# A change to a kernel

A Trainium2 kernel in raw Bass. Each change is traced through the code before it is run; then its result is given, and at the end why.

## The inputs

From the reference program:

~~~python
kernel_name = 'mk_macaron_d1_jaxref_r8_1e8380'
~~~

The reference program's inputs, by name, type and shape:

~~~text
L0_attn_x: float32 [32, 256, 128]
L0_attn_in_w1: float32 [512, 128]
L0_attn_conv_w1: float32 [256, 1, 4]
L0_attn_conv_b1: float32 [256]
L0_attn_xp_w1: float32 [40, 256]
L0_attn_dtp_w1: float32 [256, 8]
L0_attn_dtp_b1: float32 [256]
L0_attn_A_log1: float32 [256, 16]
L0_attn_Dvec1: float32 [256]
L0_attn_out_w1: float32 [128, 256]
L0_attn_in_w2: float32 [512, 128]
L0_attn_conv_w2: float32 [256, 1, 4]
L0_attn_conv_b2: float32 [256]
L0_attn_xp_w2: float32 [40, 256]
L0_attn_dtp_w2: float32 [256, 8]
L0_attn_dtp_b2: float32 [256]
L0_attn_A_log2: float32 [256, 16]
L0_attn_Dvec2: float32 [256]
L0_attn_out_w2: float32 [128, 256]
L0_ffn_gate_w: float32 [8, 128]
L0_ffn_wg: float32 [8, 512, 128]
L0_ffn_wu: float32 [8, 512, 128]
L0_ffn_wd: float32 [8, 128, 512]
~~~

## The kernel

This version passes the check below. Parts that the changes do not touch are left out, as marked.

~~~python
from contextlib import ExitStack
import concourse.bass as bass
from concourse import mybir
ACT = mybir.ActivationFunctionType
ALU = mybir.AluOpType
AX = mybir.AxisListType
F32 = mybir.dt.float32
F32R = mybir.dt.float32r
BF16 = mybir.dt.bfloat16
I32 = mybir.dt.int32
U32 = mybir.dt.uint32
NE = 8
TAPS = 4
# ... lines 14 to 23 stand in the diff
LNEXP = "natural_log_exp_and_others"
def put(heap, item):
    heap.append(item)
    i = len(heap) - 1
    while i and heap[(i - 1) // 2][:2] > item[:2]:
# ... lines 29 to 31 left out
def least(heap):
    top, item = heap[0], heap.pop()
    if heap:
        i, n = 0, len(heap)
        while 2 * i + 1 < n:
# ... lines 37 to 45 left out
class Op:
    def __init__(self, engs, fn, after, behind, ns, pri, table, takes, dma, name, size):
        self.engs, self.fn, self.after, self.behind = engs, fn, after, behind
        self.ns, self.pri, self.table, self.takes = ns, pri, table, takes
        self.dma, self.name = dma, name
        self.size = size
        self.eng = self.value = self.sem = self.seen = self.start = self.end = None
# ... lines 53 to 58 left out
        self.i, self.free, self.last = i, free, []
class Ring:
    def __init__(self, n):
        self.n, self.k, self.slots = n, 0, [[] for _ in range(n)]
    def take(self):
        i = self.k % self.n
        self.k += 1
        s = Slot(i, self.slots[i])
        self.slots[i] = s.last
        return s
class Bank:
    def __init__(self):
        self.bank, self.last, self.open = None, [], 0
# ... lines 72 to 77 left out
class Plan:
# ... lines 79 to 85 left out
    def op(self, eng, fn, after=(), behind=(), ns=200.0, pri=0.0, table=None, takes=None, dma=None, name="", size=0.0):
        engs = (eng,) if isinstance(eng, str) else tuple(eng)
        o = Op(engs, fn, list(after), list(behind), ns, pri, table, takes, dma, name, size)
        self.ops.append(o)
        return o
    def order(self):
# ... lines 92 to 107 left out
        free = {e: 0.0 for e in self.ENGS}
        bank = [(0.0, b, []) for b in self.banks]
# ... lines 110 to 120 left out
        while left:
# ... lines 122 to 205 left out
            for d, wait in o.next:
                d.left -= 1
                d.ready = max(d.ready, o.end + self.LINK.get((e, d.engs[0]), 150.0) if wait else o.end)
# ... lines 209 to 218 left out
    def emit(self, block):
# ... lines 220 to 224 left out
        for o in self.done:
            know = seen[o.eng]
            waits = {}
            for d in sorted(o.after, key=lambda d: -d.end):
                if know.get(d.sem, 0) >= d.value:
                    continue
                waits[d.sem] = max(waits.get(d.sem, 0), d.value)
# ... lines 232 to 235 left out
            if o.dma is not None:
                o.sem, step = o.dma, 16
            elif o.signals:
                o.sem, step = o.eng, 1
            else:
                step = 0
            if step:
                count[o.sem] = count.get(o.sem, 0) + step
                o.value = count[o.sem]
                o.seen = dict(know)
                o.seen[o.sem] = o.value
            queues[o.eng].append((o, waits, step))
        def play(e):
            def run(eng):
                table = None
                for o, waits, step in queues[e]:
                    if e == "act" and o.table not in (None, table):
                        table = o.table
                        eng.preload_act_table_set(table)
                    for s, v in waits.items():
                        eng.wait_ge(self.sems[s], v)
                    ins = o.fn(eng)
                    if DEBUG and ins is not None:
                        o.last_name = ins.ins.name if hasattr(ins, "ins") else ins.name
                    if step:
                        ins.then_inc(self.sems[o.sem], step)
            return run
# ... lines 263 to 266 left out
        block.sync(play("sp"))
def macaron(nc, x, cst, wT, gw, mw, rw, out, F1, F2, U=30.0):
    NB = x.shape[0]
    NT = 2 * NB
    f_ntile = lambda nb: (512 * nb + NE * 127) // 128
# ... lines 272 to 287 left out
    used = [0]
    def sb(name, shape, dt=F32):
        n = 1
        for s in shape[1:]:
# ... lines 292 to 300 stand in the diff
    DG = sb("dg", [128, 2, 2, 128])
    OW = sb("ow", [128, 2, 2, 128])
    AN = sb("an", [128, 2, 2, NS])
    VEC = sb("vec", [128, 2, 2, 2])
    GT = sb("gt", [128, NE])
    ID = sb("id", [128, 128])
# ... lines 307 to 332 stand in the diff
    XS = sb("xs", [128, 2, 2, 128])
    GG = sb("gg", [128, 3, 2, 128])
    RT = sb("rt", [128, 256])
    XR = sb("xr", [128, 2, 2, 128])
    ST = sb("st", [128, 4, 2, 6])
    MV = sb("mv", [128, 4, 2, 2])
    RS = sb("rs", [128, 4, 2, 2])
    LG = sb("lg", [128, 2, 2, NE])
# ... lines 341 to 343 left out
    OH = sb("oh", [128, 1, NE, 16], BF16)
# ... lines 345 to 348 left out
    CAR = sb("car", [128, NC, 5, NE])
    CI = sb("ci", [128, NC, NE], I32)
    NI = 16 * max((b + 3) // 4 for b in F1 + F2)
    IDX = sb("idx", [128, 2, NI])
    RK = sb("rk", [128, 2, NI])
    SLI = sb("sli", [128, 2 * NT], I32)
    PC = sb("pc", [128, NT, 2])
    EI = sb("ei", [1, NX], I32)
    PS = [ctx.enter_context(nc.psum_tensor(f"ps{i}", [128, 512], F32)) for i in (0,)]
    PSB = [ctx.enter_context(nc.psum_tensor(f"psb{i}", [128, 4, 256], F32)) for i in range(2)]
    PSP = [ctx.enter_context(nc.psum_tensor(f"psp{i}", [128, 512], F32)) for i in range(3)]
# ... lines 360 to 365 stand in the diff
    of = out.rearrange("b l d -> (b l) d")
    rows = lambda ap, r, k: ap[128 * r:128 * (r + k), :].rearrange("(k p) d -> p k d", p=128)
    sems = {}
    def sem(name):
        if name not in sems:
            sems[name] = ctx.enter_context(nc.semaphore("s_" + name))
        return name
    for e in Plan.ENGS:
        sem(e)
    P = Plan(sems, list(range(3)), stick=TUNE["stick"])
    op = P.op
# ... lines 377 to 385 stand in the diff
        def tail(self, i=None):
            return self.past[-self.n:]
    def dma(eng_ap_out, eng_ap_in):
        return lambda e: e.dma_start(eng_ap_out, eng_ap_in)
    C0 = Stream("c", 6)
    load = lambda dst, src, after=(), pri=-99.0, size=131072.0: C0.dma(dma(dst, src), after, pri, size)
    stage = [DA[:, :, :, :].rearrange("p a b c -> p (a b c)"), H[:, :, :, :].rearrange("p a b c -> p (a b c)")]
    l_id = load(ID[:, :], cst["ident"])
    l_gt = load(GT[:, :], gw)
# ... lines 395 to 419 stand in the diff
    l_vec = load(VEC[:, :, :, :], mw["vec"], pri=-87)
    l_al = load(AN[:, :, :, :], mw["al"], pri=-87)
    pw = -40.0
    a_exp = op("act", lambda e: e.activation(AN[:, :, :, :], AN[:, :, :, :], ACT.Exp), [l_al], pri=pw, table=LNEXP)
    a_neg = op("dve", lambda e: e.tensor_scalar(AN[:, :, :, :], AN[:, :, :, :], -1.0, None, op0=ALU.mult), [a_exp], pri=pw)
    c_dg = [op("dve", lambda e, d=d, h=h: e.tensor_scalar(DG[:, d, h, :], ID[:, :], VEC[:, d, h, 1:2], None, op0=ALU.mult),
               [l_id, l_vec], pri=pw) for d in range(2) for h in range(2)]
    mfree = [c_tri, c_sel, c_ce, c_mk]
    s_in = stage[1][:, 0:512].rearrange("p (a b) -> p a b", a=2)
# ... lines 429 to 436 stand in the diff
    z_lo = op("dve", lambda e: e.tensor_tensor(ZW[1][:, :, :], s_zw, ZW[0][:, :, :].bitcast(F32), ALU.subtract), [z_hi], pri=pw, ns=602)
    s_dt = XR[:, 0:2, :, :].rearrange("p a b c -> p (a b c)")
    s_dh = YT[:, 0, :]
    dt_done = []
    l_dt = load(s_dt.rearrange("p (a b) -> p a b", a=2), mw["dt"], pri=-85)
    prev = []
    for d in range(2):
        src, dst = s_dt[:, 256 * d:256 * (d + 1)], DTW[:, d, :]
        a = op("act", lambda e, src=src, dst=dst: e.activation(dst, src, ACT.Copy), [l_dt], pri=pw, ns=300)
        b = op("dve", lambda e, src=src, dst=dst: e.tensor_tensor(s_dh, src, dst.bitcast(F32), ALU.subtract), [a, prev], pri=pw)
        b2 = op("dve", lambda e: e.tensor_scalar(s_dh, s_dh, PM[:, 1:2], None, op0=ALU.mult), [b, l_pm], pri=pw)
        c = op("dve", lambda e, dst=dst: e.scalar_tensor_tensor(dst, dst.bitcast(F32), PM[:, 0:1], s_dh, ALU.mult, ALU.add), [b2], pri=pw)
# ... lines 449 to 466 stand in the diff
        fill(c, -97 if c == 0 else -60 + c)
    zero_all = Z0.tail()
    r_ln, r_xn = [Ring(2), Ring(2)], [Ring(1), Ring(NXN - 1)]
    def norm(src, after, pri, r=1):
        s, q = r_xn[r].take(), r_ln[r].take()
        s.i, q.i = s.i + r, q.i + 2 * r
        a = op("dve", lambda e: [e.bn_stats(ST[:, q.i, k, :], src[:, k, :]) for k in range(2)][-1], [after, q.free], pri=pri, ns=400)
        b = op("dve", lambda e: [e.bn_aggr(MV[:, q.i, k, :], ST[:, q.i, k, :]) for k in range(2)][-1], [a], pri=pri, ns=150)
        c = op("pool", lambda e: e.tensor_scalar(RS[:, q.i, :, 0:1], MV[:, q.i, :, 1:2], 1e-5, None, op0=ALU.add), [b, q.free], pri=pri, ns=185)
        d = op("pool", lambda e: e.tensor_tensor(RS[:, q.i, :, 1:2], RS[:, q.i, :, 0:1], PM[:, 2:4].unsqueeze(2), ALU.pow), [c, l_pm], pri=pri, ns=628)
        f = op("dve", lambda e: [e.tensor_scalar(XN[:, s.i, k, :], src[:, k, :], MV[:, q.i, k, 0:1], RS[:, q.i, k, 1:2],
                                                 op0=ALU.subtract, op1=ALU.mult) for k in range(2)][-1], [d, s.free], pri=pri, ns=512)
        q.last += [f]
        return s, f
    r_rt, r_lg, r_oh = Ring(1), Ring(2), Ring(1)
    r_idx, r_dv = [Ring(1), Ring(1)], [Ring(1), Ring(1)]
    r_pt, r_inc = Ring(1), Ring(1)
    st_xn = Stream("sxn", 3)
    class Route:
        def __init__(self, f, c, t0, nb, ci):
            self.f, self.c, self.t0, self.nb, self.ci = f, c, t0, nb, ci
            self.area = area_of[f, c]
            self.col0 = sum(areas[:self.area])
            self.idx = r_idx[f].take()
# ... lines 491 to 496 left out
            self.may_scatter, self.scattered = [], []
        def add(self, b, s, f, pri):
            XNs = XN[:, s.i, :, :]
            gb = self.t0 // 2 + b
            self.xn_stored[b] = st_xn.dma(dma(rows(XND, 2 * gb, 2), XNs), [f, xn_free.get(gb)], pri)
            blk = min(4, self.nb - (b // 4) * 4)
            if b % 4 == 0:
                self.dv, self.idxs, self.dvs = r_dv[self.f].take(), [], []
            lg, j0, f_ = r_lg.take(), 2 * (b % 4), self.f
            g, w = Bank(), r_rt.take()
            t = op("pe", lambda e: [e.matmul(PSP[g.bank][:, 128 * k:128 * (k + 1)], XNs[:, k, :], ID[:, :], is_transpose=True,
                                             start=True, stop=True) for k in range(2)][-1], [f, l_id, w.free, lg.free], takes=g, pri=pri, ns=230, name="rT")
# ... lines 509 to 526 left out
        def rank(self, b0, nb, pri):
            f, ci, ix, dv = self.f, self.ci, self.f, self.dv
            nt, S, c0 = 2 * nb, 16, 4 * b0
# ... lines 530 to 570 left out
        def place(self, pri):
            f, ci, ix, S, cur = self.f, self.ci, self.f, 4 * self.nb, self.cur
            N, PD, EN, BS = CAR[:, ci, cur, :], CAR[:, ci, 2, :], CAR[:, ci, 3, :], CAR[:, ci, 4, :]
# ... lines 574 to 576 left out
            d = op("dve", lambda e: e.tensor_tensor_scan(EN, ONE[:, 0:NE], PD, 0.0, ALU.mult, ALU.add), [c, c_one], pri=pri, ns=80)
            g = op("dve", lambda e: e.tensor_tensor(BS, EN, PD, ALU.subtract), [d], pri=pri, ns=80)
            w = r_inc.take()
            src, last = RK[:, ix, 0:S], [self.idx_w, w.free]
            for k in range(NE):
                t, dst = RA[:, 0:S], INC[:, 64 * (k % 2):64 * (k % 2) + S]
                h = op("dve", lambda e, k=k, t=t: e.tensor_scalar(t, IDX[:, ix, 0:S], float(k), BS[:, k:k + 1], op0=ALU.is_equal, op1=ALU.mult),
                       [g, last], pri=pri, ns=120)
                h2 = op("dve", lambda e, src=src, dst=dst, t=t: e.tensor_tensor(dst, src, t, ALU.add), [h], pri=pri, ns=120)
                src, last = dst, [h2]
            self.slots = op("dve", lambda e, src=src: e.tensor_copy(SLI[:, 2 * self.t0:2 * self.t0 + S], src),
                            [last, [combined.get(self.t0 // 2 + k) for k in range(self.nb)] if f else []], pri=pri, ns=100)
            self.idx.last += [self.slots]
            w.last += [self.slots]
            ej = r_inc.take()
            nj = self.nj
            jv = JV[:, 0:nj]
            src, last = None, [ej.free, l_jv, d]
            for k in range(NE):
                dst = (INC, RA)[k % 2][0:1, 0:nj]
                if k == 0:
                    fn = lambda e, dst=dst: e.tensor_scalar(dst, jv, EN[0:1, 0:1], None, op0=ALU.is_ge)
                else:
                    fn = lambda e, k=k, src=src, dst=dst: e.scalar_tensor_tensor(dst, jv, EN[0:1, k:k + 1], src, ALU.is_ge, ALU.add)
                h = op("dve", fn, [last], pri=pri, ns=120)
                src, last = dst, [h]
            self.eid = op("dve", lambda e: e.tensor_scalar(EI[:, self.col0:self.col0 + nj], src, 7.0, None, op0=ALU.min), [last, self.may_scatter], pri=pri, ns=100)
            ej.last += [self.eid]
    def copy(e, dst, src):
        return e.activation(dst, src, ACT.Copy) if e.engine == mybir.EngineType.Activation else e.tensor_copy(dst, src)
    r_xs = Ring(2)
    ld_xs = Stream("lxs", 2)
    xn_free = {}
    def scatter(R, b, p):
        s = r_xs.take()
        gb = R.t0 // 2 + b
        ld = ld_xs.dma(dma(XS[:, s.i, :, :], rows(XND, 2 * gb, 2)), [R.xn_stored[b], s.free, R.slots], p)
        xn_free[gb] = ld
        last = []
        for k in range(2):
            for j in range(2):
# ... lines 618 to 627 stand in the diff
    stored = {(f, c): [] for f in range(2) for c in range(len((F1, F2)[f]))}
    class Experts:
        def __init__(self, R):
            self.R, self.stored = R, stored[R.f, R.c]
        def tile(self, j, pri, mode):
            R = self.R
            T0, nj, YD = R.col0, R.nj, YSD[R.f, R.c]
            if j % 2 == 0:
                self.xl = r_xl.take()
                k = min(2, nj - j)
                self.ld = ld_xl.dma(dma(XL[:, self.xl.i, 0:k, :], rows(XSD[R.area], j, k)), [R.scattered, zero[R.area], self.xl.free], pri - 1.0)
                self.yo = r_yo.take()
# ... lines 640 to 647 stand in the diff
                while len(regs) < NREG:
                    regs.append(e.alloc_register(f"expert{len(regs)}"))
                i = e.matmul(PSP[g.bank][:, 0:128], src, ID[:, :], is_transpose=True, start=True, stop=True)
                e.reg_load(regs[rg.i], ecol)
# ... lines 652 to 674 stand in the diff
                mode.opens.append(c0)
# ... lines 676 to 698 stand in the diff
            self.ys.append(w)
            if j % 2 == 1 or j == nj - 1:
                k = j % 2 + 1
                o = st_yo.dma(dma(rows(YD, j + 1 - k, k), YO[:, yo.i, 0:k, :]), [self.ys], pri)
                yo.last += [o]
                self.stored.append(o)
        @property
# ... lines 706 to 712 stand in the diff
    ld_x = Stream("lx", NXI)
    def gather(R, b, E, dst, free, srcd, xafter, pri):
        x_s = r_xi.take()
        gb = R.t0 // 2 + b
# ... lines 717 to 719 left out
        ld = ld_x.dma(dma(XI[:, x_s.i, :, :], rows(srcd, 2 * gb, 2)), [xafter, x_s.free], pri)
        got = []
        for k in range(2):
            s = r_g.take()
            gs = []
            for j in range(2):
                col = 2 * (R.t0 + 2 * b + k) + j
                gs.append(op("pool", lambda e, s=s, j=j, col=col: e.indirect_dma_start(
                    out=GG[:, s.i, j, :], out_offset=None, in_=YSD[R.f, R.c], in_offset=bass.IndirectOffsetOnAxis(ap=SLI[:, col:col + 1], axis=0)),
                    [E.ready, R.slots, s.free], ns=1038, pri=pri, dma=sem(f"ga{s.i}"), size=65536.0))
            t = R.t0 + 2 * b + k
            a = op("dve", lambda e, s=s, t=t, k=k: e.scalar_tensor_tensor(
                XI[:, x_s.i, k, :], GG[:, s.i, 0, :], PC[:, t, 0:1], XI[:, x_s.i, k, :], ALU.mult, ALU.add), [gs, ld, R.pc_w], pri=pri, ns=260)
            o = op("dve", lambda e, s=s, t=t, k=k: e.scalar_tensor_tensor(
                dst[:, k, :], GG[:, s.i, 1, :], PC[:, t, 1:2], XI[:, x_s.i, k, :], ALU.mult, ALU.add), [a, free], pri=pri, ns=260)
# ... lines 735 to 738 left out
        x_s.last += got
        combined[gb] = got
        return got
    class Window:
# ... lines 743 to 749 stand in the diff
    def mamba(u, d, xn, xn_w, xr, xr_w):
        W = windows[u]
        f0 = U * (u - TUNE["f0"])
        g, xt = Bank(), r_xt.take()
        per = FL if d else ID
        def trans(e):
            for k in range(2):
# ... lines 757 to 776 stand in the diff
                     [u0, l_vec], behind=[W.opens], pri=W.pri - U, ns=400, table=SILU) for h in range(2)]
        else:
            u0 = None
            uw = [op("act", lambda e, h=h: e.activation(Uu[:, h, :], PSP[g1.bank][:, 256 * h:256 * (h + 1)], ACT.Silu, bias=VEC[:, d, h, 0:1]),
                     [m1, us.free, l_vec], behind=[W.opens], pri=W.pri - U, ns=350, table=SILU) for h in range(2)]
        g1.last += [u0] if u0 else uw
        g2, sz = Bank(), r_sz.take()
# ... lines 784 to 790 stand in the diff
        if TUNE["copyz"]:
            z0 = op(("act", "dve"), lambda e: copy(e, szv, PSP[g2.bank][:, :]), [m2, sz.free], pri=f0, ns=480)
            zw = op("act", lambda e: e.activation(szv, szv, ACT.Silu), [z0], behind=[W.opens], pri=W.pri - U, ns=520, table=SILU)
        else:
            z0 = None
            zw = op("act", lambda e: e.activation(szv, PSP[g2.bank][:, :], ACT.Silu),
                    [m2, sz.free], behind=[W.opens], pri=W.pri - U, ns=480, table=SILU)
        g2.last += [z0 or zw]
        xt.last += [m1, m2]
        W.ops += uw + [zw]
        W.opens += [u0 or m1, z0 or m2]
        fp = U * (u - TUNE["fp"])
        g3, ss = Bank(), r_ss.take()
        S = SS[ss.i]
        def xdbl(e):
            for h in range(2):
# ... lines 807 to 815 stand in the diff
        tmp = DU[:, du.i, :, :].rearrange("p a b -> p (a b)")
        dlv = DL[:, dl.i, :, :].rearrange("p a b -> p (a b)")
        e1 = op("act", lambda e: e.activation(tmp, PSP[g4.bank][:, :], ACT.Abs), [m4, du.free], pri=fp, ns=480)
        e2 = op("act", lambda e: e.activation(tmp, tmp, ACT.Exp, scale=-1.0), [e1], pri=fp, ns=520, table=LNEXP)
        e3 = op("act", lambda e: e.activation(tmp, tmp, ACT.Ln, bias=1.0), [e2], pri=fp, ns=520, table=LNEXP)
        e4 = op("dve", lambda e: e.scalar_tensor_tensor(dlv, PSP[g4.bank][:, :], 0.0, tmp, ALU.max, ALU.add), [e3, dl.free], pri=fp, ns=663)
        g4.last += [e4]
        e5 = op("pool", lambda e: e.tensor_tensor(tmp, dlv, Uu[:, :, :].rearrange("p a b -> p (a b)"), ALU.mult), [e4], pri=fp, ns=1225)
        yb = r_y.take()
        m5 = op("pe", lambda e: [e.matmul(PY[:, 256 * k + 128 * h:256 * k + 128 * (h + 1)], Uu[:, h, 128 * k:128 * (k + 1)], DG[:, d, h, :],
                                          start=k == 0 and h == 0, stop=False, skip_group_check=True) for k in range(2) for h in range(2)][-1],
                [uw, c_dg, yb.free], pri=U * u, ns=900)
        us.last += [m3, e5, m5]
        exps, sums, bw, cw, dls, dus = [], [], [], [], [], []
# ... lines 830 to 847 stand in the diff
                                                              start=True, stop=True) for j in range(4)][-1], [s2, c_sel, bscan[0]], pri=pq[0] - TUNE["bc"] * U, ns=440)
            bw.append(mb)
            gate = [mb, e5, bscan[1]]
            mls = []
            for hf, dst in ((0, oth), (1, raw)):
                ml = op("dve", lambda e, raw=raw, dst=dst, hf=hf: e.tensor_tensor(
                    dst[:, :, :], raw[:, :, :], DU[:, du.i, hf, :].unsqueeze(1).to_broadcast([128, 4, 256]), ALU.mult), gate + mls, pri=pq[0] + (0.01 * hf - TUNE["ml"]) * U, ns=1135)
                mls.append(ml)
            dus.append(mls)
            bscan[:] = []
            for hf, src in ((0, oth), (1, raw)):
                da, hs = r_da.take(), r_h.take()
                p = pq[hf]
                ex = [op("act", lambda e, da=da, j=j, hf=hf, n0=n0: e.activation(
                    DA[:, da.i, j, 1:256], DL[:, dl.i, hf, 1:256], ACT.Exp, scale=AN[:, d, hf, n0 + j:n0 + j + 1]),
                    [e4, da.free, a_neg, z_da], pri=p - TUNE["ex"] * U, ns=400, table=LNEXP) for j in range(4)]
                exps.append(ex)
                sc = op("dve", lambda e, src=src, da=da, hs=hs: e.tensor_tensor_scan(
                    H[:, hs.i, :, :].rearrange("p a b -> p (a b)"), DA[:, da.i, :, :].rearrange("p a b -> p (a b)"),
                    src[:, :, :].rearrange("p a b -> p (a b)"), 0.0, ALU.mult, ALU.add), [mls[hf], ex, hs.free], pri=p - TUNE["ml"] * U, ns=1135)
                da.last += [sc]
                bscan.append(sc)
                hc = op("pool", lambda e, hs=hs, cb=cb: e.tensor_tensor(H[:, hs.i, :, :], H[:, hs.i, :, :], CB[:, cb.i, :, :], ALU.mult),
                        [sc, cw], pri=p, ns=2303)
                cb.last.append(hc)
                yt = op("pe", lambda e, hs=hs, hf=hf, end=n0 == NS - 4: [e.matmul(
                    PY[:, 256 * k + 128 * hf:256 * k + 128 * (hf + 1)], H[:, hs.i, j, 128 * k:128 * (k + 1)], ID[:, :], is_transpose=True,
                    start=False, stop=end, skip_group_check=True) for k in range(2) for j in range(4)][-1], [hc], behind=[m5], pri=p - TUNE["yt"] * U, ns=870)
                hs.last += [yt]
                sums.append(yt)
                dls.append(ex)
        ss.last += bw + [m4]
        dl.last += [dls, e5]
        du.last += [dus]
        pe_ = U * (u + 1 - TUNE["pe"])
        sy = SZ[:, sz.i, :, :]
        yg = op("dve", lambda e: e.tensor_tensor(sy.rearrange("p a b -> p (a b)"), PY[:, :], sy.rearrange("p a b -> p (a b)"), ALU.mult),
                [sums, m5, zw], pri=pe_, ns=602)
        yb.last += [yg]
        g6, yts = Bank(), r_yt.take()
        t6 = op("pe", lambda e: [e.matmul(PSP[g6.bank][:, 256 * h + 128 * k:256 * h + 128 * (k + 1)], sy[:, k, 128 * h:128 * (h + 1)], ID[:, :],
                                          is_transpose=True, start=True, stop=True) for h in range(2) for k in range(2)][-1], [yg, yts.free], takes=g6, pri=pe_, ns=440, name="yT")
# ... lines 890 to 906 left out
    R = {(f, c): None for f in range(2) for c in range(len(chunks[f]))}
    E = {}
    st_x2, st_o = Stream("sx2", 3), Stream("so", 2)
# ... lines 910 to 918 left out
    def ffn1_add(c, b, pri):
        r = chunk(0, c)
        s = r_xi.take()
        ld = ld_x.dma(dma(XI[:, s.i, :, :], rows(xf, r.t0 + 2 * b, 2)), [s.free], pri - 3)
# ... lines 923 to 936 left out
    ahead = min(len(F1), 1 + TUNE["ahead"])
# ... lines 938 to 958 left out
    for c in range(1, len(F1)):
        lo, hi = opens[c], 2 * beg1[c] - 2
# ... lines 961 to 994 left out
    def window_tiles(w):
        W, n = windows[w], len(fill[w])
        for i, (f, c, j) in enumerate(fill[w]):
            E[f, c].tile(j, W.pri - U * TUNE["g0"] + U * TUNE["g1"] * (i + 0.5) / n, W)
    for w in range(2 * NB):
        at(w - 1.5, window_tiles, w)
    box = {}
    def front(b, pri):
        c = max(c for c in range(len(F1)) if beg1[c] <= b)
        xr = r_xr.take()
        XRv = XR[:, xr.i, :, :]
        got = gather(R[0, c], b - beg1[c], E[0, c], XRv, [xr.free, dt_done], xf, [], pri)
# ... lines 1007 to 1013 left out
    def after(b, pri):
# ... lines 1015 to 1017 left out
        x2_st[b] = st_x2.dma(dma(rows(X2D, 2 * b, 2), XRv), w7, pri)
# ... lines 1019 to 1021 left out
    for b in range(NB):
        at(2 * b - TUNE["pg"], front, b, U * (2 * b - TUNE["pg"]))
        at(2 * b - 0.9, unit, b, 0)
        at(2 * b + 0.1, unit, b, 1)
        at(2 * b + 2.05, after, b, U * (2 * b + 2 + TUNE["af"]))
    c = len(F2) - 1
    end = 2 * NB
    for b in range(F2[c]):
        at(end + 2.1, lambda b: scatter(R[1, c], b, U * end + 5), b)
    for i, (k, j) in enumerate(rest):
        at(end + 2.2, lambda k, j, i: E[1, k].tile(j, U * end - 30 + 0.1 * i, None), k, j, i)
    for j in range(nt2[c]):
        at(end + 2.3, lambda j: E[1, c].tile(j, U * end + 10 + j, None), j)
    for b in range(F2[c]):
# ... lines 1036 to 1042 stand in the diff
        DEBUG.append(P)
        if "plan" in DEBUG:
            return
    with nc.Block() as block:
        P.emit(block)
    ctx.close()
DEBUG = []
def host_arrays(inputs):
    import numpy as np
    g = lambda n: np.asarray(inputs[n], dtype=np.float32)
    a = {}
    a["x"] = np.ascontiguousarray(g("L0_attn_x"))
    wg, wu, wd = g("L0_ffn_wg"), g("L0_ffn_wu"), g("L0_ffn_wd")
    a["w_gu"] = np.ascontiguousarray(np.stack([wg, wu], 1).transpose(3, 0, 1, 2))
    a["w_wd"] = np.ascontiguousarray(wd.reshape(NE, 128, 4, 128).transpose(3, 0, 2, 1))
    a["w_gt"] = np.ascontiguousarray(g("L0_ffn_gate_w").T)
    inx, inz, cw, xp, dt, ow, vec, al = [], [], [], [], [], [], [], []
    for s in "12":
        w = g("L0_attn_in_w" + s)
        inx.append(w[:256].T)
        inz.append(w[256:].T)
# ... lines 1064 to 1077 stand in the diff
        al.append(g("L0_attn_A_log" + s).reshape(2, 128, NS).transpose(1, 0, 2))
    for n, v in (("inx", inx), ("inz", inz), ("cw", cw), ("xp", xp), ("dt", dt), ("ow", ow), ("vec", vec), ("al", al)):
        a["m_" + n] = np.ascontiguousarray(np.stack(v, 1))
    f = np.float32
    a["c_ident"] = np.eye(128, dtype=f)
# ... lines 1083 to 1092 stand in the diff
    cc.append(m.reshape(128, NE * 16))
# ... lines 1094 to 1101 stand in the diff
def program(nc, aps, out, F1, F2, **kw):
    pick = lambda p: {k[2:]: v for k, v in aps.items() if k.startswith(p)}
    w = pick("w_")
    macaron(nc, aps["x"], pick("c_"), w, w["gt"], pick("m_"), None, out, F1, F2, **kw)
CH1 = [4, 4, 8, 16]
CH2 = [16, 8, 4, 4]
def kernel(**inputs):
# ... lines 1109 to 1112 left out
    aps = {n: nc.dram_tensor(f"in_{n}", a.shape, F32, kind="ExternalInput").ap() for n, a in arrays.items()}
    out = nc.dram_tensor("out_0_dram", arrays["x"].shape, F32, kind="ExternalOutput").ap()
# ... lines 1115 to 1117 left out
~~~

## The check

Each version is built for the chip and then run in the instruction-level simulator with its race detector on. The run must end, and the outputs must be finite and agree with the reference within bounds. A version can fail by a data race, a semaphore race, a deadlock, NaN or inf, wrong values, a read of memory that it has not written, or a refusal by the build. The simulator fills memory that was never written with NaN and refuses most reads of bytes that still belong to an earlier tile.

## Change 1, to the kernel above

~~~diff
--- before.py
+++ after.py
@@ -14,10 +14,12 @@
 NS = 16
 NQ = 8
 WINQ = 4
-NPARK = 6
+NPARK = 8
 NREG = 8
+NGW = 3
+NCB = 4
 TUNE = dict(f0=0.9, early=1, fp=0.5, up0=0.45, up1=0.075, g0=1.0, g1=0.9, stick=2.0, copyz=1,
-            bc=0.15, cv=0.1, ex=0.1, yt=0.1, ml=0.0, pe=0.0, pg=1.6, ahead=2, split=0.45, cap1=5, cap2=5, rate=9.0, outs=0.8, af=0.2)
+            bc=0.15, gw=0.2, cv=0.1, ex=0.1, yt=0.1, ml=0.0, pe=0.0, pg=1.6, ahead=2, split=0.45, cap1=5, cap2=5, rate=9.0, outs=0.8, af=0.2)
 NXI = 4
 NXN = 3
 SILU = "silu_and_others"
@@ -292,9 +294,9 @@
             n *= s
         used[0] += n * (2 if dt == BF16 else 4)
         return ctx.enter_context(nc.sbuf_tensor(name, shape, dt))
-    GU = [sb(f"gu{i}", [128, NE, 512], F32R) for i in range(4)]
+    GW = [sb(f"gw{i}", [128, NGW, 512]) for i in range(2)]
     WD = sb("wd", [128, NE, 4, 128])
-    WC = sb("wc", [128, 2, TAPS, 256])
+    WC = [sb(f"wc{i}", [128, 2, TAPS, 256], F32R) for i in range(2)]
     ZW = [sb(f"zw{i}", [128, 2, 256], F32R) for i in range(2)]
     XPW = sb("xpw", [128, 2, 2, 128])
     DTW = sb("dtw", [128, 2, 256], F32R)
@@ -307,26 +309,26 @@
     FL = sb("fl", [128, 128])
     TRI = sb("tri", [128, 128], BF16)
     ONE = sb("one", [128, 128], BF16)
-    SEL = sb("sel", [128, 32], F32R)
+    SEL = sb("sel", [128, 16], F32R)
     CE = sb("ce", [128, NE, 16], BF16)
     MK = sb("mk", [128, 128], BF16)
     JV = sb("jv", [1, 80])
     PM = sb("pm", [128, 4])
     DA = sb("da", [128, 4, 4, 256])
     H = sb("h", [128, 3, 4, 256])
-    CB = sb("cb", [128, 2, 4, 256])
+    CB = sb("cb", [128, NCB, 4, 256])
+    CS = sb("cs", [128, 2, 256])
+    ZR = sb("zr", [128, 8, 128])
     Uu = sb("u", [128, 2, 256])
     DL = sb("dl", [128, 2, 2, 256])
     DU = sb("du", [128, 2, 2, 256])
     SZ = sb("sz", [128, 2, 2, 256])
     SS = [sb(f"ss{i}", [128, 256], F32R) for i in range(2)]
-    XT = sb("xt", [128, 260])
-    XH = [sb("xth", [128, 256], F32R), sb("xtl", [128, 256], F32R)]
+    XH = [sb("xth", [128, 260], F32R), sb("xtl", [128, 260], F32R)]
     YT = sb("yt", [128, 2, 256])
     PG = sb("pg", [128, NPARK, 512])
-    PX = [sb("pxh", [128, NPARK, 128], F32R), sb("pxl", [128, NPARK, 128], F32R)]
+    PX = sb("px", [128, NPARK, 128])
     XL = sb("xl", [128, 2, 2, 128])
-    HT = sb("ht", [128, 2, 4, 128])
     YO = sb("yo", [128, 2, 2, 128])
     XI = sb("xi", [128, NXI, 2, 128])
     XN = sb("xn", [128, NXN, 2, 128])
@@ -360,6 +362,7 @@
     PY = PS[0]
     dr = lambda name, rows: nc.dram_tensor(name, (rows, 128), F32, kind="Internal").ap()
     XND, X2D = dr("xn_d", 256 * NB), dr("x2_d", 256 * NB)
+    CD = nc.dram_tensor("c_d", (2 * NB, 16, 256), F32, kind="Internal").ap()
     XSD = [dr(f"xs{i}_d", 128 * n) for i, n in enumerate(areas)]
     YSD = {(f, c): dr(f"ys{f}_{c}_d", 128 * n) for f in range(2) for c, n in enumerate((nt1, nt2)[f])}
     xf = x.rearrange("b l d -> (b l) d")
@@ -377,9 +380,9 @@
     class Stream:
         def __init__(self, name, n):
             self.name, self.n, self.k, self.past = name, n, 0, []
-        def dma(self, fn, after=(), pri=0.0, size=131072.0):
+        def dma(self, fn, after=(), pri=0.0, size=131072.0, ns=475.0):
             d = self.past[-self.n] if len(self.past) >= self.n else None
-            o = op("sp", fn, [after, d], ns=475.0, pri=pri, dma=sem(f"{self.name}{self.k % self.n}"), name=self.name, size=size)
+            o = op("sp", fn, [after, d], ns=ns, pri=pri, dma=sem(f"{self.name}{self.k % self.n}"), name=self.name, size=size)
             self.past.append(o)
             self.k += 1
             return o
@@ -395,25 +398,12 @@
     l_fl = load(FL[:, :], cst["flip"])
     l_jv = load(JV[:, :], cst["jv"])
     l_pm = load(PM[:, :], cst["pm"])
-    k_cc = load(stage[1][:, 0:416], cst["cc"])
+    k_cc = load(stage[1][:, 0:400], cst["cc"])
     cc = lambda dst, a, b: op("pool", lambda e: e.tensor_copy(dst, stage[1][:, a:b]), [k_cc], pri=-98)
-    c_tri, c_sel = cc(TRI[:, :], 0, 128), cc(SEL[:, :], 128, 160)
-    c_ce, c_mk = cc(CE[:, :, :].rearrange("p a b -> p (a b)"), 160, 288), cc(MK[:, :], 288, 416)
+    c_tri, c_sel = cc(TRI[:, :], 0, 128), cc(SEL[:, :], 128, 144)
+    c_ce, c_mk = cc(CE[:, :, :].rearrange("p a b -> p (a b)"), 144, 272), cc(MK[:, :], 272, 400)
     c_one = op("pool", lambda e: e.memset(ONE[:, :], 1.0), pri=-99)
-    z_src = op("pool", lambda e: e.memset(CB[:, :, :, :], 0.0), pri=-99, ns=2000)
-    gstage = Ring(4)
-    gu_done = {}
-    for i in range(NE):
-        s = gstage.take()
-        st = stage[0][:, 1024 * s.i:1024 * (s.i + 1)]
-        ld = load(st.rearrange("p (a b) -> p a b", a=2), wT["gu"][:, i, :, :], [s.free], pri=-95, size=524288.0)
-        for g in range(2):
-            src = st[:, 512 * g:512 * (g + 1)]
-            hi = op("act", lambda e, src=src, g=g, i=i: e.activation(GU[2 * g][:, i, :], src, ACT.Copy), [ld], pri=-90 + i, ns=520)
-            lo = op("dve", lambda e, src=src, g=g, i=i: e.tensor_tensor(
-                GU[2 * g + 1][:, i, :], src, GU[2 * g][:, i, :].bitcast(F32), ALU.subtract), [hi], pri=-90 + i, ns=602)
-            gu_done[i, g] = lo
-            s.last += [hi, lo]
+    z_src = op("pool", lambda e: e.memset(ZR[:, :, :], 0.0), pri=-99, ns=900)
     l_wd = load(WD[:, :, :, :], wT["wd"], pri=-88, size=2097152.0)
     l_xp = load(XPW[:, :, :, :], mw["xp"], pri=-87)
     l_ow = load(OW[:, :, :, :], mw["ow"], pri=-87)
@@ -429,8 +419,15 @@
     l_in = load(s_in, mw["inx"], [mfree], pri=-86)
     s_cw = stage[1][:, 512:2560].rearrange("p (a b c) -> p a b c", a=2, b=TAPS)
     l_cw = load(s_cw, mw["cw"], [mfree], pri=-86)
-    c_wc = [op("pool", lambda e, d=d, k=k: e.tensor_tensor(WC[:, d, k, :], s_in[:, d, :], s_cw[:, d, k, :], ALU.mult),
-               [l_in, l_cw], pri=pw, ns=700) for d in range(2) for k in range(TAPS)]
+    c_wc = []
+    for d in range(2):
+        s_wc = stage[0][:, 1024 * d:1024 * (d + 1)].rearrange("p (a b) -> p a b", a=TAPS)
+        p = [op("pool", lambda e, d=d, k=k, s_wc=s_wc: e.tensor_tensor(s_wc[:, k, :], s_in[:, d, :], s_cw[:, d, k, :], ALU.mult),
+                [l_in, l_cw], pri=pw, ns=700) for k in range(TAPS)]
+        hi = op("act", lambda e, d=d, s_wc=s_wc: e.activation(WC[0][:, d, :, :], s_wc, ACT.Copy), [p], pri=pw, ns=940)
+        lo = op("dve", lambda e, d=d, s_wc=s_wc: e.tensor_tensor(WC[1][:, d, :, :], s_wc, WC[0][:, d, :, :].bitcast(F32), ALU.subtract),
+                [hi], pri=pw, ns=1135)
+        c_wc += [hi, lo]
     s_zw = stage[1][:, 2560:3072].rearrange("p (a b) -> p a b", a=2)
     l_zw = load(s_zw, mw["inz"], pri=-86)
     z_hi = op("act", lambda e: e.activation(ZW[0][:, :, :], s_zw, ACT.Copy), [l_zw], pri=pw, ns=520)
@@ -449,18 +446,17 @@
         prev = [c]
         dt_done.append(c)
     o_s = [op("dve", lambda e, i=i: e.memset(SS[i][96:128, :].bitcast(F32), 1.0), pri=pw) for i in range(2)]
-    z_xt = op("dve", lambda e: e.memset(XT[:, 0:3], 0.0), pri=pw)
-    stage_done = [gu_done[i, g] for i in range(NE) for g in range(2)] + c_wc + [z_hi, z_lo]
+    z_xt = [op("dve", lambda e, i=i: e.memset(XH[i][:, 0:3].bitcast(F32), 0.0), pri=pw) for i in range(2)]
+    stage_done = c_wc + [z_hi, z_lo]
     z_da = op("dve", lambda e: e.memset(DA[:, :, :, 0:1], 0.0), [stage_done], pri=pw)
     Z0 = Stream("z", 4)
-    zs = CB[:, :, :, :].rearrange("p a b c -> p (a b c)").rearrange("p (k d) -> p k d", d=128)
     zero = {}
     def fill(c, pri):
         r0, r1 = 0, areas[c]
         o = []
         while r0 < r1:
-            k = min(16, r1 - r0)
-            o.append(Z0.dma(dma(rows(XSD[c], r0, k), zs[:, 0:k, :]), [z_src], pri, 65536.0 * k))
+            k = min(8, r1 - r0)
+            o.append(Z0.dma(dma(rows(XSD[c], r0, k), ZR[:, 0:k, :]), [z_src], pri, 65536.0 * k))
             r0 += k
         zero[c] = Z0.tail()
     for c in range(len(areas)):
@@ -618,10 +614,12 @@
                 col = 2 * (R.t0 + 2 * b + k) + j
                 last.append(op("pool", lambda e, k=k, col=col: e.indirect_dma_start(
                     out=XSD[R.area], out_offset=bass.IndirectOffsetOnAxis(ap=SLI[:, col:col + 1], axis=0), in_=XS[:, s.i, k, :], in_offset=None),
-                    [ld, R.slots, R.may_scatter], ns=1038, pri=p, dma=sem(f"sc{s.i}"), size=65536.0))
+                    [ld, R.slots, R.may_scatter, zero[R.area]], ns=1038, pri=p, dma=sem(f"sc{s.i}"), size=65536.0))
         s.last += last
         R.scattered += last[-1:]
-    r_xl, r_pk, r_ht, r_yo = Ring(2), Ring(NPARK), Ring(2), Ring(2)
+    r_xl, r_pk, r_yo = Ring(2), Ring(NPARK), Ring(2)
+    r_gw, ld_gw = [Ring(NGW), Ring(NGW)], [Stream("lg", NGW), Stream("lu", NGW)]
+    spregs = []
     r_reg = Ring(NREG)
     regs = []
     ld_xl, st_yo = Stream("lxl", 2), Stream("syo", 2)
@@ -640,8 +638,7 @@
                 self.ys = []
             xl, yo, s = self.xl, self.yo, r_pk.take()
             g = Bank()
-            h, l = PX[0][:, s.i, :], PX[1][:, s.i, :]
-            gate, src = PG[:, s.i, :], XL[:, xl.i, j % 2, :]
+            x, gate, src = PX[:, s.i, :], PG[:, s.i, :], XL[:, xl.i, j % 2, :]
             ecol = EI[0:1, T0 + j:T0 + j + 1]
             rg = r_reg.take()
             def first(e):
@@ -652,23 +649,32 @@
                 return i
             t = op("pe", first, [self.ld, l_id, s.free, R.eid, rg.free], takes=g, pri=pri, ns=110, name="xT")
             xl.last += [t]
-            a = op("act", lambda e: e.activation(h, PSP[g.bank][:, 0:128], ACT.Copy), [t, s.free], pri=pri, ns=160)
-            b = op("dve", lambda e: e.tensor_tensor(l, PSP[g.bank][:, 0:128], h.bitcast(F32), ALU.subtract), [a, s.free], pri=pri, ns=200)
-            g.last += [b]
-            def three(bank, w):
+            a = op(("act", "dve"), lambda e: copy(e, x, PSP[g.bank][:, 0:128]), [t, s.free], pri=pri, ns=160)
+            g.last += [a]
+            def weights(n, pri):
+                w = r_gw[n].take()
                 def run(e):
-                    r = e.snap(regs[rg.i], min_val=0, max_val=NE - 1)
-                    for n, (p, q) in enumerate(((h, w), (h, w + 1), (l, w))):
-                        i = e.matmul(PSP[bank.bank][:, :], p, GU[q][:, bass.ds(r, 1), :], start=n == 0, stop=n == 2)
+                    while len(spregs) < 2:
+                        spregs.append(e.alloc_register(f"row{len(spregs)}"))
+                    e.reg_load(spregs[n], ecol)
+                    r = e.snap(spregs[n], min_val=0, max_val=NE - 1)
+                    return e.dma_start(GW[n][:, w.i, :].unsqueeze(1), wT["gu"][:, bass.ds(r, 1), n, :])
+                return w, ld_gw[n].dma(run, [R.eid, w.free], pri, 262144.0, 870.0)
+            def product(bank, n, w):
+                def run(e):
+                    for k in range(4):
+                        i = e.matmul(PSP[bank.bank][:, 128 * k:128 * (k + 1)], GW[n][:, w.i, 128 * k:128 * (k + 1)], x, start=True, stop=True)
                     return i
                 return run
             g2 = Bank()
-            m = op("pe", three(g2, 0), [a, b, R.eid, gu_all], takes=g2, pri=pri, ns=700, name="gate")
+            w0, l0 = weights(0, pri - TUNE["gw"] * U)
+            m = op("pe", product(g2, 0, w0), [a, l0], takes=g2, pri=pri, ns=870, name="gate")
+            w0.last += [m]
             if mode is None:
                 c = op("act", lambda e: e.activation(gate, PSP[g2.bank][:, :], ACT.Silu), [m, s.free], pri=pri, ns=480, table=SILU)
                 g2.last += [c]
             else:
-                c0 = op("act", lambda e: e.activation(gate, PSP[g2.bank][:, :], ACT.Copy), [m, s.free], pri=pri, ns=480)
+                c0 = op(("act", "dve"), lambda e: copy(e, gate, PSP[g2.bank][:, :]), [m, s.free], pri=pri, ns=480)
                 g2.last += [c0]
                 c = op("act", lambda e: e.activation(gate, gate, ACT.Silu), [c0], behind=[mode.opens], pri=mode.pri - U, ns=520, table=SILU)
                 mode.ops.append(c)
@@ -676,23 +682,19 @@
                 pri = mode.pri + (TUNE["up0"] + mode.n * TUNE["up1"]) * U
                 mode.n += 1
             g3 = Bank()
-            m2 = op("pe", three(g3, 2), [a, b, R.eid, gu_all], behind=[c], takes=g3, pri=pri, ns=700, name="up")
+            w1, l1 = weights(1, pri - TUNE["gw"] * U)
+            m2 = op("pe", product(g3, 1, w1), [a, l1], behind=[c], takes=g3, pri=pri, ns=870, name="up")
+            w1.last += [m2]
             d = op("dve", lambda e: e.tensor_tensor(gate, PSP[g3.bank][:, :], gate, ALU.mult), [c, m2], pri=pri, ns=602)
             g3.last += [d]
-            g4, ht = Bank(), r_ht.take()
-            t2 = op("pe", lambda e: [e.matmul(PSP[g4.bank][:, 128 * k:128 * (k + 1)], gate[:, 128 * k:128 * (k + 1)], ID[:, :],
-                                              is_transpose=True, start=True, stop=True) for k in range(4)][-1], [d, ht.free], takes=g4, pri=pri, ns=440, name="hT")
-            s.last += [t2]
-            v = op(("act", "dve"), lambda e: copy(e, HT[:, ht.i, :, :].rearrange("p a b -> p (a b)"), PSP[g4.bank][:, :]), [t2, ht.free], pri=pri, ns=480)
-            g4.last += [v]
             g5 = Bank()
             def down(e):
                 r = e.snap(regs[rg.i], min_val=0, max_val=NE - 1)
                 for k in range(4):
-                    i = e.matmul(PSP[g5.bank][:, 0:128], HT[:, ht.i, k, :], WD[:, bass.ds(r, 1), k, :], start=k == 0, stop=k == 3)
+                    i = e.matmul(PSP[g5.bank][:, 0:128], gate[:, 128 * k:128 * (k + 1)], WD[:, bass.ds(r, 1), k, :], start=k == 0, stop=k == 3)
                 return i
-            m3 = op("pe", down, [v, R.eid, l_wd, yo.free], takes=g5, pri=pri, ns=900, name="down")
-            ht.last += [m3]
+            m3 = op("pe", down, [d, R.eid, l_wd, yo.free], takes=g5, pri=pri, ns=870, name="down")
+            s.last += [m3]
             rg.last += [m3]
             w = op(("act", "dve"), lambda e: copy(e, YO[:, yo.i, j % 2, :], PSP[g5.bank][:, 0:128]), [m3, yo.free], pri=pri, ns=160)
             g5.last += [w]
@@ -706,7 +708,6 @@
         def ready(self):
             assert len(self.stored) == (self.R.nj + 1) // 2
             return self.stored[-2:]
-    gu_all = [gu_done[i, g] for i in range(NE) for g in range(2)]
     r_g = Ring(3)
     combined = {}
     r_xi = Ring(NXI)
@@ -743,7 +744,8 @@
         def __init__(self, pri):
             self.pri, self.ops, self.opens, self.n = pri, [], [], 0
     windows = [Window(U * (u - 0.5)) for u in range(2 * NB + 1)]
-    r_da, r_h, r_cb, r_y = Ring(4), Ring(3), Ring(2), Ring(1)
+    r_da, r_h, r_cb, r_y, r_cs = Ring(4), Ring(3), Ring(NCB), Ring(1), Ring(2)
+    st_c, ld_c = Stream("sc", 2), Stream("lc", NCB)
     bpair, bscan = [0], [None, None]
     r_u, r_ss, r_dl, r_du, r_sz, r_xt, r_yt = Ring(1), Ring(2), Ring(2), Ring(2), Ring(2), Ring(1), Ring(1)
     hist = []
@@ -757,20 +759,20 @@
                 i = e.matmul(PSP[g.bank][:, 128 * k:128 * (k + 1)], xn[:, 1 - k if d else k, :], per[:, :], is_transpose=True, start=True, stop=True)
             return i
         t = op("pe", trans, [xn_w, l_id, l_fl, xt.free], takes=g, pri=f0, ns=220, name="mT")
-        x0 = op("act", lambda e: e.activation(XT[:, 3:259], PSP[g.bank][:, 0:256], ACT.Copy), [t, xt.free, z_xt], pri=f0, ns=270)
-        x1 = op("act", lambda e: e.activation(XH[0][:, :], PSP[g.bank][:, 0:256], ACT.Copy), [t, xt.free], pri=f0, ns=270)
-        x2 = op("dve", lambda e: e.tensor_tensor(XH[1][:, :], PSP[g.bank][:, 0:256], XH[0][:, :].bitcast(F32), ALU.subtract), [x1, xt.free], pri=f0, ns=330)
-        g.last += [x0, x2]
+        x1 = op("act", lambda e: e.activation(XH[0][:, 3:259], PSP[g.bank][:, 0:256], ACT.Copy), [t, xt.free], pri=f0, ns=270)
+        x2 = op("dve", lambda e: e.tensor_tensor(XH[1][:, 3:259], PSP[g.bank][:, 0:256], XH[0][:, 3:259].bitcast(F32), ALU.subtract), [x1, xt.free], pri=f0, ns=330)
+        g.last += [x2]
         g1 = Bank()
         def conv(e):
             for h in range(2):
                 for k in range(TAPS):
-                    i = e.matmul(PSP[g1.bank][:, 256 * h:256 * (h + 1)], WC[:, d, k, 128 * h:128 * (h + 1)], XT[:, k:k + 256],
-                                 start=k == 0, stop=k == TAPS - 1)
+                    for n, (a, b) in enumerate(((0, 0), (0, 1), (1, 0))):
+                        i = e.matmul(PSP[g1.bank][:, 256 * h:256 * (h + 1)], WC[a][:, d, k, 128 * h:128 * (h + 1)], XH[b][:, k:k + 256],
+                                     start=k == 0 and n == 0, stop=k == TAPS - 1 and n == 2)
             return i
         early = hist[-1]["exps"][max(TUNE["early"], 0)] if hist else []
         us = r_u.take()
-        m1 = op("pe", conv, [x0, c_wc, us.free], behind=[early if TUNE["early"] >= 0 else None], takes=g1, pri=f0, ns=3450, name="conv")
+        m1 = op("pe", conv, [x1, x2, z_xt, c_wc, us.free], behind=[early if TUNE["early"] >= 0 else None], takes=g1, pri=f0, ns=2600, name="conv")
         if TUNE["copyz"]:
             u0 = op("act", lambda e: e.activation(Uu[:, :, :].rearrange("p a b -> p (a b)"), PSP[g1.bank][:, :], ACT.Copy), [m1, us.free], pri=f0, ns=480)
             uw = [op("act", lambda e, h=h: e.activation(Uu[:, h, :], Uu[:, h, :], ACT.Silu, bias=VEC[:, d, h, 0:1]),
@@ -784,7 +786,7 @@
         def zmm(e):
             for k in range(2):
                 for n, (a, b) in enumerate(((0, 0), (0, 1), (1, 0))):
-                    i = e.matmul(PSP[g2.bank][:, 256 * k:256 * (k + 1)], XH[a][:, 128 * k:128 * (k + 1)], ZW[b][:, d, :], start=n == 0, stop=n == 2)
+                    i = e.matmul(PSP[g2.bank][:, 256 * k:256 * (k + 1)], XH[a][:, 3 + 128 * k:3 + 128 * (k + 1)], ZW[b][:, d, :], start=n == 0, stop=n == 2)
             return i
         m2 = op("pe", zmm, [x1, x2, z_lo, sz.free], behind=[m1], takes=g2, pri=f0, ns=700, name="z")
         szv = SZ[:, sz.i, :, :].rearrange("p a b -> p (a b)")
@@ -807,9 +809,13 @@
                 i = e.matmul(PSP[g3.bank][:, 0:256], XPW[:, d, h, :], Uu[:, h, :], start=h == 0, stop=h == 1)
             return i
         m3 = op("pe", xdbl, [uw, l_xp, ss.free, o_s], takes=g3, pri=fp, ns=870, name="xdbl")
-        s1 = op("act", lambda e: e.activation(S[0:104, :], PSP[g3.bank][0:104, 0:256], ACT.Copy), [m3, ss.free, o_s], pri=fp, ns=270)
-        s2 = op("dve", lambda e: e.tensor_tensor(S[64:104, :], PSP[g3.bank][64:104, 0:256], S[64:104, :].bitcast(F32), ALU.subtract), [s1], pri=fp, ns=340)
-        g3.last += [s2]
+        s1 = op("act", lambda e: e.activation(S[0:88, :], PSP[g3.bank][0:88, 0:256], ACT.Copy), [m3, ss.free, o_s], pri=fp, ns=270)
+        cs = r_cs.take()
+        s3 = op("act", lambda e: copy(e, CS[32:48, cs.i, :], PSP[g3.bank][32:48, 0:256]), [m3, cs.free], pri=fp, ns=270)
+        s2 = op("dve", lambda e: e.tensor_tensor(S[64:88, :], PSP[g3.bank][64:88, 0:256], S[64:88, :].bitcast(F32), ALU.subtract), [s1, s3], pri=fp, ns=340)
+        s4 = st_c.dma(dma(CD[u], CS[32:48, cs.i, :]), [s3], fp, 16384.0)
+        cs.last += [s4]
+        g3.last += [s2, s3]
         g4, dl, du = Bank(), r_dl.take(), r_du.take()
         m4 = op("pe", lambda e: [e.matmul(PSP[g4.bank][:, 256 * h:256 * (h + 1)], DTW[:, d, 128 * h:128 * (h + 1)], S[:, :], start=True, stop=True)
                                  for h in range(2)][-1], [s2, dt_done, du.free, dl.free], takes=g4, pri=fp, ns=230, name="dt")
@@ -830,18 +836,9 @@
         for q4 in range(NS // 4):
             n0 = 4 * q4
             pq = [U * (u + (2 * q4 + 1 + h) / NQ) for h in range(2)]
-            cb, cw = r_cb.take(), []
-            for k in range(2):
-                gc = Bank()
-                mc = op("pe", lambda e, gc=gc, k=k, n0=n0: [e.matmul(
-                    PSP[gc.bank][:, 256 * j:256 * (j + 1)], SEL[:, 16 + n0 + 2 * k + j:17 + n0 + 2 * k + j].to_broadcast([128, 128]), S[:, :],
-                    start=True, stop=True) for j in range(2)][-1], [s2, c_sel, cb.free, zero_all], takes=gc, pri=pq[0] - TUNE["bc"] * U, ns=220, name="C")
-                vc = op("act", lambda e, gc=gc, k=k, cb=cb: e.activation(
-                    CB[:, cb.i, 2 * k:2 * k + 2, :].rearrange("p a b -> p (a b)"), PSP[gc.bank][:, :], ACT.Copy), [mc, cb.free, zero_all],
-                    pri=pq[0] - TUNE["cv"] * U, ns=480)
-                gc.last += [vc]
-                cw.append(vc)
-                ss.last.append(mc)
+            cb = r_cb.take()
+            cw = ld_c.dma(dma(CB[:, cb.i, :, :], CD[u, n0:n0 + 4, :].unsqueeze(0).to_broadcast([128, 4, 256])),
+                          [s4, cb.free], pq[0] - TUNE["cv"] * U, 524288.0)
             raw, oth = PSB[bpair[0] % 2], PSB[(bpair[0] + 1) % 2]
             bpair[0] += 1
             mb = op("pe", lambda e, raw=raw, n0=n0: [e.matmul(raw[:, j, :], SEL[:, n0 + j:n0 + j + 1].to_broadcast([128, 128]), S[:, :],
@@ -1036,7 +1033,7 @@
         at(end + 4, ffn2_out, c, b, U * (end + 2))
     for t, _, fn, args in sorted(agenda, key=lambda a: a[:2]):
         fn(*args)
-    op("sp", lambda e: e.nop(), [st_o.tail(), st_x2.tail(), st_xn.tail(), st_yo.tail(), zero_all, C0.tail()], pri=1e9, name="end")
+    op("sp", lambda e: e.nop(), [st_o.tail(), st_c.tail(), st_x2.tail(), st_xn.tail(), st_yo.tail(), zero_all, C0.tail()], pri=1e9, name="end")
     P.order()
     if DEBUG:
         print("sbuf", used[0], "busy", {k: round(v / 1000, 1) for k, v in P.busy.items()}, "ops", len(P.done))
@@ -1064,14 +1061,14 @@
         cw.append(np.broadcast_to(g("L0_attn_conv_w" + s)[:, 0, :].T[None], (128, TAPS, 256)))
         q = g("L0_attn_xp_w" + s)
         m = np.zeros((128, 256), np.float32)
-        m[0:40] = q
-        m[40:48] = q[0:8]
-        m[64:104] = q
+        m[0:24] = m[64:88] = q[0:24]
+        m[24:32] = q[0:8]
+        m[32:48] = q[24:40]
         xp.append(m.T.reshape(2, 128, 128).transpose(1, 0, 2))
         r = np.zeros((128, 256), np.float32)
         t = g("L0_attn_dtp_w" + s).T
-        r[0:8] = r[40:48] = r[64:72] = t
-        r[104] = r[105] = g("L0_attn_dtp_b" + s)
+        r[0:8] = r[24:32] = r[64:72] = t
+        r[96] = r[97] = g("L0_attn_dtp_b" + s)
         dt.append(r)
         ow.append(g("L0_attn_out_w" + s).T.reshape(2, 128, 128).transpose(1, 0, 2))
         vec.append(np.stack([g("L0_attn_conv_b" + s), g("L0_attn_Dvec" + s)], -1).reshape(2, 128, 2).transpose(1, 0, 2))
@@ -1083,10 +1080,9 @@
     a["c_flip"] = np.ascontiguousarray(np.eye(128, dtype=f)[::-1])
     t = np.arange(128)
     tri = -(t[:, None] >= t[None, :]).astype(f)
-    sel = np.zeros((128, 32), f)
+    sel = np.zeros((128, 16), f)
     for n in range(16):
         sel[8 + n, n] = sel[72 + n, n] = 1
-        sel[24 + n, 16 + n] = sel[88 + n, 16 + n] = 1
     cc = [tri, sel, np.broadcast_to(np.arange(NE, dtype=f)[None, :, None], (128, NE, 16)).reshape(128, -1)]
     m = np.ones((128, NE, 16), f)
     m[:, :, 0] = 0
@@ -1094,8 +1090,8 @@
     a["c_cc"] = np.ascontiguousarray(np.concatenate(cc, 1))
     a["c_jv"] = (128 * np.arange(80, dtype=f))[None]
     pm = np.zeros((128, 4), f)
-    pm[0:8, 0] = pm[64:72, 0] = pm[104, 0] = 1
-    pm[40:48, 1] = pm[105, 1] = 1
+    pm[0:8, 0] = pm[64:72, 0] = pm[96, 0] = 1
+    pm[24:32, 1] = pm[97, 1] = 1
     pm[:, 2:4] = -0.5
     a["c_pm"] = pm
     return a
~~~

### Trace

1. The diff, in order.
   - Constants: NPARK becomes 8, NGW=3, NCB=4, and `gw` enters TUNE.
   - SBUF: GU (4 tiles), XT and HT leave. GW, CS and ZR arrive. WC becomes two F32R tiles, SEL has 16 columns, CB has 4 slots, XH has 260 columns, and PX is one plain tile.
   - DRAM `c_d` [2*NB,16,256] arrives, and `Stream.dma` gains `ns`.
   - Constants staging: `cc` is 400 wide; zero source is ZR; WC hi/lo is staged in DA.
   - `z_xt` clears XH columns 0:3; fills go 8 tiles at a time.
   - Scatter also waits on `zero[R.area]`.
   - Experts: dynamic weight loads into GW, transposed products, no hT step.
   - Mamba: conv uses three F32R products; x_dbl rows are repacked; C goes through CS, `c_d` and a broadcast load to CB, with streams `"sc"` and `"lc"`.
   - Host: xp, dt, sel and pm rows are renumbered.

2. Space per partition. GU removes 65536 bytes, XT 1040, HT 4096, PX 2048 and SEL 64. Additions are GW 12288, WC 8192, CB 8192, CS 2048, ZR 4096, PG 4096 and XH 32. The sum falls by 33840 bytes, so space closes.

3. Expert products. GW chunk k is [d, f 128] as lhsT and `x` is [d, token] as rhs, so the output is [f, token] in columns 128k. `down` takes `gate[:, 128k:128(k+1)]` as lhsT [f, token] against `WD[f, r, k, d]`, giving [token, d]. The host's `transpose(3, 0, 2, 1)` supplies that layout. The orientation is right without hT. Each product has K=128 and writes one 2 KiB bank, with each 128-column group single-shot.

4. GW slots. Tiles 0, 1, 2 use slots 0, 1, 2; tile 3 reuses slot 0 with `w.free` = the matmul of tile 0. The load waits on `R.eid`, and the product waits on `l0`. SP's own registers are reloaded right before each DMA on the same queue. The `s.last += [m3]` line holds gate and x until the down product. This closes.

5. Conv. XH columns 0:3 come from `z_xt` and 3:259 from x1 and x2. Tap 3 reads 3:259, so column 259 is never read. `m1` waits on x1, x2, z_xt and c_wc. `start` is set only at k=0, n=0 for each half; half 1 starts after half 0 has finished in that bank, so clearing its bits loses no open sum. `zmm` reads from 3, which is correct.

6. Staging. `s_wc` for d=0 is DA words 0:1024 and for d=1 1024:2048. `z_da` waits on `stage_done`, which holds c_wc, and each exps op waits on `z_da`. The constant slices 0:128, 128:144, 144:272 and 272:400 match the host concatenation. ZR, 8 tiles wide, is written by `z_src` before each fill.

7. Row map of x_dbl. The host sets rows 0:24 and 64:88 to q[0:24], 24:32 to q[0:8] and 32:48 to C. SEL picks rows 8+n and 72+n, which are B high and B low. DTW uses 0:8, 24:32, 64:72 and bias rows 96, 97. PM agrees: masks at 0:8, 64:72, 96 and 24:32, 97. Rows 24:32 of S hold the high part of dt and meet the low part of DTW, so the algebra holds.

8. Who writes each partition of S? `o_s` is `memset(SS[i][96:128, :]...)`, giving 96 to 127. `s1` is `activation(S[0:88, :], ...)`, giving 0 to 87. `s2` rewrites 64 to 87. Before the change `s1` wrote 0:104, which overlapped the memset, so all 128 rows were covered. Now does anything write 88 to 95? The only SS writers among the printed lines are these three, and the whole of s1, s2 and o_s is printed. Rows 88:96 of both SS tiles stay unwritten.

9. Who reads them? `m4` multiplies `DTW[:, d, ...]` with `S[:, :]` over all 128 partitions, and `mb` does the same with SEL. DTW and SEL are zero in those rows, but zero times NaN is NaN, and the systolic sum runs over all K=128 rows. On u=0, ss slot 0, every element of the dt product in bank g4 becomes NaN. Then `e1` to `e4` carry it into DL, the exps and the scan. The next u takes slot 1 with the same hole, and u=2 reuses slot 0 with the hole still there. Nothing ever fills it, on any schedule.

10. The C path. `s3` fills CS[32:48], on the same lanes as the PSUM rows. `s4` stores it and `ld_c` waits on s4 before broadcasting rows n0:n0+4. CB reuse has cb.free = hc of four quads before. In data terms the round trip is ordered, given sound semaphores.

11. Semaphore names. `Stream("sc", 2)` builds `sem("sc0")` and `sem("sc1")`. Scatter uses `dma=sem(f"sc{s.i}")` with `r_xs = Ring(2)`, also `sc0` and `sc1`. The `sem` function returns the existing one for a repeated name, so SP's stores and Pool's scatters increment the same two semaphores. `emit` gives one running `count` over both. Suppose four outstanding scatter DMAs are counted before s4: its value is then 64 + 16 over the old base. The Trainium skill's DMA page says that increments of two DMAs in flight can fill each other's count on one semaphore. That is a real second fault.

12. Which is met first? At u=0, s3 is followed by s2 (about 340 ns) and m4 (about 230 ns). The store s4 needs around 2 µs to complete by the same page's fixed cost, and the ambiguous wait of `ld_c` comes after that. The NaN in m4 should therefore come earlier; earlier waits on sc0/sc1 involve Pool increments only. A detector that judges increments when they are issued could still report the shared semaphore first.

13. Weighing. The unwritten rows 88:96 of S are certain and poison the dt product at the first unit; the shared `sc0`/`sc1` semaphores rank second. The read is of unwritten memory, but it shows as NaN from the fill inside a matmul. The forecast is NaN on the way, with a semaphore race as the main alternative.

Verdict before the run: it produces NaN or inf (chance of passing: 3 in 100).

### Result

The version read memory that it had not written, or went out of bounds.

~~~text
RuntimeError: Attempt to read data for sbuf tensor ss0 (id: 38) accessed memory that's partially uninitialized
~~~

## Trying a fix

Steps 8 and 9 found this: the message's `ss0` is SS tile 0, partly uninitialized because rows 88:96 have no writer. Widening `s1` to 0:96 supplies the zeros of x_dbl. Step 11's shared semaphores are mended too, by renaming the `"sc"` stream.

~~~diff
--- before.py
+++ after.py
@@ -746,5 +746,5 @@
     windows = [Window(U * (u - 0.5)) for u in range(2 * NB + 1)]
     r_da, r_h, r_cb, r_y, r_cs = Ring(4), Ring(3), Ring(NCB), Ring(1), Ring(2)
-    st_c, ld_c = Stream("sc", 2), Stream("lc", NCB)
+    st_c, ld_c = Stream("stc", 2), Stream("lc", NCB)
     bpair, bscan = [0], [None, None]
     r_u, r_ss, r_dl, r_du, r_sz, r_xt, r_yt = Ring(1), Ring(2), Ring(2), Ring(2), Ring(2), Ring(1), Ring(1)
@@ -810,5 +810,5 @@
             return i
         m3 = op("pe", xdbl, [uw, l_xp, ss.free, o_s], takes=g3, pri=fp, ns=870, name="xdbl")
-        s1 = op("act", lambda e: e.activation(S[0:88, :], PSP[g3.bank][0:88, 0:256], ACT.Copy), [m3, ss.free, o_s], pri=fp, ns=270)
+        s1 = op("act", lambda e: e.activation(S[0:96, :], PSP[g3.bank][0:96, 0:256], ACT.Copy), [m3, ss.free, o_s], pri=fp, ns=270)
         cs = r_cs.take()
         s3 = op("act", lambda e: copy(e, CS[32:48, cs.i, :], PSP[g3.bank][32:48, 0:256]), [m3, cs.free], pri=fp, ns=270)
~~~

`xdbl` has 128 stationary columns, so PSUM rows 88:96 are written, as zeros. With `o_s` on 96:128, all rows of both S tiles are then defined before `m4` and `mb`. The C stores get two semaphores of their own, and each store waits for the one two back. No space is added. What remains is a fault hidden so far in the dynamic weight loads, the broadcast load of C or the offset F32R conv operands; a pass is likelier. Chance of passing: 80 in 100.

The patched version passed the check.

The run shows that the check refuses nothing more with both hunks in; the patched version was not run on a chip. The patch cures the fault: the rows get values in every unit, with no wait added and nothing of the change given up. The rename to `"stc"` separates the stores from the scatters on `sc0` and `sc1`. No run tested that hunk alone, so it is not proven necessary.

## Why change 1 failed

The deciding rule comes from the check: it refuses a matmul read like that of `m4` or `mb` of bytes never written, even where the matching rows of `DTW` and `SEL` are zero. Before the change, the copy to row 104 overlapped the memset from row 96.

On a chip the rows would hold leftover bytes times zero weights: harmless if finite, harmful if a leftover is NaN or inf. The code does not settle which, and it was not run.

The trace in hindsight. The cause was right, but the predicted form was not: the run refused the read instead of carrying NaN onward. Step 8 decided it, by listing every writer of `SS` and finding 88 to 95 uncovered.

Step 12 has the order right but the form wrong in "The NaN in m4 should therefore come earlier", and step 13 is false in "it shows as NaN from the fill inside a matmul". The read itself was refused. Step 9's NaN chain through `e1` to `e4` was likewise never reached.

The result settles that the hole in S is met before any report on the shared semaphores of step 11. It leaves that race unproved; the patched version lacks it through the rename. The sum of 33840 bytes in step 2 recounts correctly.

To carry over. When a change narrows a write into a tile, list the written ranges and check that they cover every row that a later instruction reads. For a matmul this includes the rows whose weights are zero. This check can refuse a read of such a gap as unwritten memory, as it did here, before any NaN spreads.
